# A change to a kernel

A Trainium2 kernel in raw Bass. Each change is traced through the code before it is run; then its result is given, and at the end why.

## The inputs

From the reference program:

~~~python
kernel_name = 'mk_adaln_d1_jaxref_r8_0be8da'
~~~

The reference program's inputs, by name, type and shape:

~~~text
L0_attn_x: float32 [8, 512, 128]
L0_attn_pre_norm_w: float32 [128]
L0_attn_conv_w: float32 [128, 1, 4]
L0_attn_conv_b: float32 [128]
L0_attn_w_a: float32 [128, 128]
L0_attn_w_i: float32 [128, 128]
L0_attn_w_v: float32 [128, 128]
L0_attn_out_proj_w: float32 [128, 128]
L0_attn_decay_bias: float32 [128]
L0_attn_ffn_norm_w: float32 [128]
L0_attn_w_gate_up: float32 [1024, 128]
L0_attn_w_down: float32 [128, 512]
L0_ffn_gamma: float32 [128]
L0_ffn_beta: float32 [128]
L0_ffn_Wr: float32 [128, 8]
L0_ffn_br: float32 [8]
L0_ffn_W1: float32 [8, 128, 512]
L0_ffn_b1: float32 [8, 512]
L0_ffn_W2: float32 [8, 512, 128]
L0_ffn_b2: float32 [8, 128]
L0_c: float32 [8, 128]
L0_wmod: float32 [128, 768]
~~~

## The kernel

This version passes the check below. Parts that the changes do not touch are left out, as marked.

~~~python
import math
from contextlib import ExitStack
import concourse.bass as bass
from concourse import mybir
F32 = mybir.dt.float32
BF16 = mybir.dt.bfloat16
U32 = mybir.dt.uint32
I32 = mybir.dt.int32
ALU = mybir.AluOpType
ACT = mybir.ActivationFunctionType
AX_X = mybir.AxisListType.X
P = 128
CHUNK = 64
TAPS = 4
TOP = 2
WAYS = 2
RING = 8
Y_RING = 4
W1_RING, LAG = 4, 3
LN_EPS = 1e-5
RMS_EPS = 1e-6
A_MIN = 1e-10
LOG_A_MIN = math.log(A_MIN)
OM_MIN = 1e-8
GATE_MIN = 0.25
SA, CA, GA, SB, CB, GB = range(6)
RES, TMP, SCR, CONV, AA, II, OM, LL, CD, EE = range(10)
F_RES, F_TMP, F_SILU, F_XN, F_IN, F_ACT = 0, 1, 2, 4, 5, 6
F_XNT = F_ACT + 3
LN_AT = (0, 2, 2)
def layer_kernel(nc, x, cT, wmod, conv_w, conv_b, pre_w, w_aT, w_iT, w_vT, out_wT, decay_b, ffn_w, w_guT, w_dT,
                 gamma, beta, w_r, b_r, w1, b1_by_feature, w2, b2, ident, scan_mask, iota, partition_id, out):
    B, T, D = x.shape
    E, _, F = w1.shape
    NT = T // P
    TT = B * NT
    G = B // WAYS
    FC = F // P
    GC = w_guT.shape[1] // P // 2
    NC = T // CHUNK
    HALVES = 2
    HT, HB = TT // HALVES, B // HALVES
    HS = -(-((TOP * HT * P + E * (P - 1)) // P) // RING) * RING
    ST = HALVES * HS
    HQ, QN = HS // RING, ST // RING
    assert QN - HQ - 1 == HB
    mods_dram = nc.dram_tensor("mods_scratch", [B, 6 * D], F32, kind="Internal").ap()
    shift_dram = nc.dram_tensor("shift_scratch", [1, E * D], F32, kind="Internal").ap()
    xn_dram = [nc.dram_tensor(f"xn_scratch{h}", [HT * P, D], F32, kind="Internal").ap() for h in range(HALVES)]
    y_dram = [nc.dram_tensor(f"y_scratch{h}", [HS * P, D], F32, kind="Internal").ap() for h in range(HALVES)]
    with ExitStack() as ctx:
        def sb(name, shape, dt=F32):
            return ctx.enter_context(nc.sbuf_tensor(name, shape, dt))
        def sem(name):
            return ctx.enter_context(nc.semaphore(name))
        def sems(name, n):
            return [sem(f"{name}{i}") for i in range(n)]
        banks = [ctx.enter_context(nc.psum_tensor(f"bank{i}", [P, 512], F32)) for i in range(8)]
# ... lines 59 to 98 left out
        before = sb("before", [P, P], BF16)
# ... lines 100 to 113 left out
        def flat(w, a, n, rows=P):
            return work[w][0:rows, a:a + -(-n // T), :].rearrange("p a t -> p (a t)")[:, 0:n]
# ... lines 116 to 179 left out
        DOWN_BANK = (0, 4)
        hr_buf = [buf[:, TMP] for buf in mix_buf]
        def ways(g):
            return () if g is None else range(WAYS)
        def seq(g, p):
            return g * WAYS + p + 1
        def in_rounds(eng, round_of, beside_last=()):
            round_of(0, None, None)
            round_of(1, 0, None)
            with eng.Fori(2, G) as g:
                round_of(g, g - 1, g - 2)
            round_of(None, G - 1, G - 2)
            round_of(None, None, G - 1, beside_last)
        def x_of(g, p):
            return xs[:, bass.ds(g * WAYS + p, 1)].rearrange("p b n d -> p (b n) d")
        def at_place(beside, place):
            if place < len(beside) and beside[place]:
                beside[place]()
        def wait_apart(eng, settled, count, s, value):
            if not isinstance(value, int):
                value = eng.to_reg(value)
            eng.wait_ge(settled, count)
            eng.wait_ge(s, value)
        def after_first(s, n):
            return not isinstance(s, int) or s >= n
        def tiles(ap):
            return ap.rearrange("p (n d) -> p n d", d=D)
        def each_tile(row, n=NT):
            return row.unsqueeze(1).to_broadcast([P, n, row.shape[-1]])
        @block.sync
        def _(sp):
# ... lines 211 to 252 left out
            def store_y(half, q):
                for r in range(RING):
                    sp.wait_ge(y_ready, q * RING + r + 1)
                    sp.dma_start(y_dram[half][bass.ds((q * RING + r - half * HS) * P, P)],
                                 y_sb[r % Y_RING]).then_inc(y_stored[r % Y_RING], 16)
            def store_out(i, h):
                b = i * 2 + h
                sp.wait_ge(out_ready[h], i + 1)
                sp.dma_start(out[bass.ds(b, 1)].rearrange("b t d -> (b t) d").rearrange("(n p) d -> p n d", p=P),
                             tiles(mixed[h])).then_inc(out_stored[h], 16)
            with sp.Fori(0, HQ) as q:
                store_y(0, q)
            store_y(1, HQ)
            with sp.Fori(0, HB // 2) as i:
                for h in range(2):
                    store_y(1, HQ + 1 + i * 2 + h)
                    store_out(i, h)
            with sp.Fori(HB // 2, B // 2) as i:
# ... lines 271 to 275 left out
        def _(pe):
# ... lines 277 to 284 left out
            def turn(src, bank, done):
                for n in range(NT):
                    mm = pe.transpose(banks[bank][:, n * P:(n + 1) * P], src[:, n * P:(n + 1) * P], ident_sb[:])
                mm.then_inc(done, 1)
            def gate_up(g, chunks):
                for p in ways(g):
                    for c in range(GC):
                        if p * GC + c not in chunks:
                            continue
                        pe.wait_ge(hnT_copied, seq(g, p))
                        if p or c >= 2:
                            pe.wait_ge(act_ready, (g * WAYS + p) * GC + c - 1)
                        pe.matmul(banks[4 + 2 * (c % 2)][:], wgu_sb[:, c], turned[p][:],
                                  start=True, stop=True).then_inc(gate_mm, 1)
                        pe.matmul(banks[5 + 2 * (c % 2)][:], wgu_sb[:, GC + c], turned[p][:],
                                  start=True, stop=True).then_inc(up_mm, 1)
            def down(g, p):
                if g is not None:
                    pe.wait_ge(act_ready, (g * WAYS + p) * GC + GC)
                    for n in range(NT):
                        for c in range(GC):
                            mm = pe.matmul(banks[DOWN_BANK[p]][:, n * P:(n + 1) * P],
                                           ffn_buf[p][:, F_ACT + c, n * P:(n + 1) * P],
                                           wd_sb[:, c], start=(c == 0), stop=(c == GC - 1))
                    mm.then_inc(down_mm, 1)
            def turn_group(g, srcs, ready, done, copied):
                for p in ways(g):
                    pe.wait_ge(ready, seq(g, p))
                    if p:
                        pe.wait_ge(copied, seq(g, p - 1))
                    turn(srcs[p], 0, done)
            def round_of(n, a, b, beside=()):
                if b is not None:
                    pe.wait_ge(rows_loaded, 16 * 7)
# ... lines 319 to 326 left out
                gate_up(b, range(GC, GC + 2))
                at_place(beside, 0)
                if a is not None and b is not None:
                    pe.wait_ge(hrT_copied, seq(a, WAYS - 1))
                down(b, 0)
                gate_up(b, range(GC + 2, WAYS * GC))
                down(b, 1)
                at_place(beside, 1)
                for p in ways(a):
                    pe.wait_ge(rec_ready, seq(a, p))
# ... lines 337 to 364 left out
            def ranks(h):
                pe.wait_ge(counts_ready, h + 1)
                pe.wait_ge(*((tokens_ready, h) if h else (x2_ready, B)))
                counts = count_bf[:, h * HT:(h + 1) * HT].rearrange("p t e -> p (t e)")
                pe.matmul(banks[3 - h][:, 0:HT * E], before[:], counts, start=True, stop=True)
                pe.matmul(banks[3 - h][:, HT * E:2 * HT * E], ones_bf[:], counts,
                          start=True, stop=True).then_inc(ranks_mm, 1)
            def table(h):
                to = banks[2 + h][:, 0:2 * HS]
                pe.wait_ge(hot_ready, h + 1)
                pe.matmul(to, ones_bf[:], zeros_bf[:], start=True, stop=False)
                for k in range(TOP):
                    for t in range(HT):
                        pe.matmul(to, hot_slot[:, k, t], token_part[:, k, t].rearrange("p a s -> p (a s)"),
                                  start=False, stop=False)
                pe.matmul(to, ones_bf[:], zeros_bf[:], start=False, stop=True).then_inc(table_full, 1)
            def shift_products():
                pe.wait_ge(b1_relu_ready, 1)
                pe.wait_ge(expert_w_loaded, 32)
                for e in range(E):
                    half, at = divmod(e * D, 512)
                    for c in range(FC):
                        mm = pe.matmul(banks[5 + half][0:1, at:at + D], b1_relu[:, e * FC + c:e * FC + c + 1],
                                       w2_sb[:, e, c], start=(c == 0), stop=(c == FC - 1))
                mm.then_inc(shift_mm, 1)
            def first_table():
                table(0)
                shift_products()
            in_rounds(pe, round_of, (lambda: ranks(0), first_table))
            pe.wait_ge(experts_ready, 1)
            pe.wait_ge(shift_ready, 1)
            def turn_x(pair, par, r):
                s = (pair * 2 + par) * RING + r
                pe.wait_ge(x_gathered[par][r], pair * 16 + 16)
                if after_first(s, 2):
                    pe.wait_ge(xT_copied, s - 1)
                pe.transpose(banks[4 + r % 2][:, 0:P], x_slots[par][r], ident_sb[:]).then_inc(xT_mm, 1)
            def expert(s):
                return pe.value_load(expert_of[0:1, bass.ds(s, 1)], min_val=0, max_val=E - 1)
            def first(pair, par, r):
                s = (pair * 2 + par) * RING + r
                pe.wait_ge(xT_copied, s + 1)
                pe.wait_ge(w1_placed, s + 1)
                if after_first(s, 2):
                    pe.wait_ge(hT_ready, s - 1)
                for c in range(FC):
                    mm = pe.matmul(banks[r % 2][:, c * P:(c + 1) * P], w1_now[r % W1_RING][:, c * P:(c + 1) * P],
                                   xT_sb[r % 2], start=True, stop=True)
                mm.then_inc(hT_mm, 1)
            def second(pair, par, r):
                s = (pair * 2 + par) * RING + r
                e = expert(s)
                pe.wait_ge(hT_ready, s + 1)
                if after_first(s, 2):
                    pe.wait_ge(y_ready, s - 1)
                for c in range(FC):
                    mm = pe.matmul(banks[6 + r % 2][:, 0:D], hT_sb[r % 2][:, c * P:(c + 1) * P],
                                   w2_sb[:, bass.ds(e, 1), c].rearrange("p e d -> p (e d)"),
                                   start=(c == 0), stop=(c == FC - 1))
                mm.then_inc(y_mm, 1)
            def pass_of(s):
                return s // (2 * RING), s // RING % 2, s % RING
# ... lines 427 to 434 left out
            pe.wait_ge(experts_ready, 2)
            with pe.Fori(1, QN // 2) as pair:
                for s in range(2 * RING):
                    for lag, stage in enumerate(stages):
                        before_it, par, r = pass_of(s - lag)
                        stage(pair + before_it if before_it else pair, par, r)
            for s in range(ST, ST + 2):
                for lag, stage in enumerate(stages):
# ... lines 443 to 445 left out
        def _(act):
# ... lines 447 to 452 left out
            def mean_square(g, k, src, ready):
                for p in ways(g):
                    act.wait_ge(ready, seq(g, p))
                    for n in range(NT):
                        ins = nc.scalar.activation(tiles(mix_buf[p][:, (TMP, EE)[k]])[:, n], tiles(src[p])[:, n], ACT.Square,
                                                   scale=D ** -0.5, accum_out=sumsq[k * WAYS + p][:, n:n + 1])
                    ins.then_inc(rms_sum[k], 1)
            def over_rms(g, k, src, done):
                for p in ways(g):
                    act.wait_ge(rms_rstd[k], seq(g, p))
                    for n in range(NT):
                        ins = nc.scalar.activation(tiles(hr_buf[p])[:, n], tiles(src[p])[:, n], ACT.Copy,
                                                   scale=rstd[k * WAYS + p][:, n:n + 1])
                    ins.then_inc(done, 1)
            def silu(g, chunks):
                for p in ways(g):
                    for c in range(GC):
                        if p * GC + c not in chunks:
                            continue
                        act.wait_ge(gate_mm, (g * WAYS + p) * GC + c + 1)
                        if c >= 2:
                            act.wait_ge(act_ready, (g * WAYS + p) * GC + c - 1)
                        nc.scalar.activation(ffn_buf[p][:, F_SILU + c % 2], banks[4 + 2 * (c % 2)][:],
                                             ACT.Silu).then_inc(silu_ready, 1)
            h0, x2 = [h[:] for h in h_next], [buf[:, F_IN] for buf in ffn_buf]
            def round_of(n, a, b, beside=()):
                at_place(beside, 0)
                silu(b, range(2, GC))
                for p in ways(a):
# ... lines 482 to 502 left out
                for p in range(WAYS):
                    silu(b, range(GC + 2 + p, GC + 3 + p))
                    if a is not None:
# ... lines 506 to 508 left out
                        nc.scalar.activation(buf[:, CD], buf[:, CD], ACT.Exp).then_inc(decay, 1)
                at_place(beside, 1)
                mean_square(n, 0, h0, h_ready)
                over_rms(n, 0, h0, hr_ready)
# ... lines 513 to 531 left out
            def softmax_exp(h):
                at = slice(h * HT, (h + 1) * HT)
                act.wait_ge(shifted, h + 1)
                nc.scalar.activation(probs[:, at], probs[:, at], ACT.Exp).then_inc(exp_ready, 1)
            def first_softmax():
                softmax_exp(0)
            def relu_b1():
                act.wait_ge(rows_loaded, 16 * 7)
                act.wait_ge(xg_ready, B)
                nc.scalar.activation(b1_relu, b1_cols[:].rearrange("p e c -> p (e c)"),
                                     ACT.Relu).then_inc(b1_relu_ready, 1)
            in_rounds(act, round_of, (first_softmax, relu_b1))
            softmax_exp(1)
            def copy_x(q, r):
                act.wait_ge(xT_mm, q * RING + r + 1)
                nc.scalar.copy(xT_sb[r % 2], banks[4 + r % 2][:, 0:P]).then_inc(xT_copied, 1)
            def relu_h(q, r):
                s = q * RING + r
                e = act.value_load(expert_of[0:1, bass.ds(s, 1)], min_val=0, max_val=E - 1)
                act.wait_ge(hT_mm, s + 1)
                for c in range(FC):
                    at = slice(c * P, (c + 1) * P)
                    ins = nc.scalar.activation(hT_sb[r % 2][:, at], banks[r % 2][:, at], ACT.Relu,
                                               bias=b1_cols[:, bass.ds(e, 1), c])
                ins.then_inc(hT_ready, 1)
            act.wait_ge(experts_ready, 1)
            for s in range(2 * RING):
                copy_x(*divmod(s, RING))
                if s >= 1:
                    relu_h(*divmod(s - 1, RING))
            act.wait_ge(experts_ready, 2)
            with act.Fori(2, QN) as q:
                for r in range(RING):
                    copy_x(q, r)
                    relu_h(q if r >= 1 else q - 1, (r - 1) % RING)
            relu_h(QN - 1, RING - 1)
        @block.vector
        def _(dve):
# ... lines 570 to 613 left out
            def centred(g, k, src, dst, row_scale):
                for p in ways(g):
                    dve.wait_ge(ln_mv[k], seq(g, p))
                    for n in range(NT):
                        ins = nc.vector.scalar_tensor_tensor(
                            out=tiles(dst(p))[:, n], in0=src(p)[:, n], scalar=mv[LN_AT[k] * WAYS + p][:, n, 0:1],
                            in1=row_scale(p), op0=ALU.subtract, op1=ALU.mult)
                    ins.then_inc(xhat[k], 1)
            def shifted_rows(g, k, dst, row_shift):
                for p in ways(g):
                    dve.wait_ge(ln_rstd[k], seq(g, p))
                    dve.wait_ge(xhat[k], seq(g, p))
                    for n in range(NT):
                        h = tiles(dst(p))[:, n]
                        ins = nc.vector.scalar_tensor_tensor(
                            out=h, in0=h, scalar=rstd[LN_AT[k] * WAYS + p][:, n:n + 1], in1=row_shift(p),
                            op0=ALU.mult, op1=ALU.add)
                    ins.then_inc((h_ready, h2_ready, xn_ready)[k], 1)
            def row(g, p, k):
                return mods[:, bass.ds(g * WAYS + p, 1), k].rearrange("p b d -> p (b d)")
            def gated(g, chunks):
                for p in ways(g):
                    for c in range(GC):
                        if p * GC + c not in chunks:
                            continue
                        dve.wait_ge(silu_ready, (g * WAYS + p) * GC + c + 1)
                        dve.wait_ge(up_mm, (g * WAYS + p) * GC + c + 1)
                        nc.vector.tensor_tensor(ffn_buf[p][:, F_ACT + c], banks[5 + 2 * (c % 2)][:],
                                                ffn_buf[p][:, F_SILU + c % 2], ALU.mult).then_inc(act_ready, 1)
            def feed_out(g, p):
                if g is None:
                    return
                part = tiles(ffn_buf[p][:, F_RES])
                dve.wait_ge(down_mm, seq(g, p))
                dve.wait_ge(h2_free, seq(g, p))
                nc.vector.tensor_tensor(part, tiles(banks[DOWN_BANK[p]][:]),
                                        mods[:, bass.ds(g * WAYS + p, 1), GA].to_broadcast([P, NT, D]),
                                        ALU.mult).then_inc(ffn_gated, 1)
                dve.wait_ge(xg_ready, seq(g, p))
                dve.wait_ge(ffn_gated, seq(g, p))
                nc.vector.tensor_tensor(x_of(g, p), x_of(g, p), part, ALU.add).then_inc(x1_ready, 1)
            def h0(p):
                return h_next[p][:]
            def h2(p):
                return ffn_buf[p][:, F_RES]
            def xn(p):
                return ffn_buf[p][:, F_XN]
            def round_of(n, a, b, beside=()):
                gated(b, range(2))
                at_place(beside, 0)
                for k in range(TAPS):
                    for p in ways(a):
                        y, tap = mix_buf[p][:, CONV], taps[:, TAPS - 1 - k:TAPS - k]
                        h = padded[p][:, TAPS - 1 - k:TAPS - 1 - k + T]
                        if k == 0:
                            dve.wait_ge(hrT_copied, seq(a, p))
                            ins = nc.vector.tensor_scalar(y, h, tap, convb_sb[:], ALU.mult, ALU.add)
                        else:
                            dve.wait_ge(conv_step, (a * TAPS + k - 1) * WAYS + p + 1)
                            ins = nc.vector.scalar_tensor_tensor(out=y, in0=h, scalar=tap, in1=y, op0=ALU.mult,
                                                                 op1=ALU.add)
                        ins.then_inc(conv_step, 1)
                gated(b, range(2, GC))
                at_place(beside, 1)
                stats_of(n, 0, lambda p: x_of(n, p), lambda p: (x_loaded[p], n * 16 + 16))
                for p in ways(a):
                    buf = mix_buf[p]
                    dve.wait_ge(a_ready, seq(a, p))
                    nc.vector.tensor_scalar(buf[:, LL], buf[:, AA], A_MIN, None, ALU.max).then_inc(a_clip, 1)
                    dve.wait_ge(a_sq, seq(a, p))
                    nc.vector.tensor_scalar(buf[:, OM], buf[:, OM], -1.0, -OM_MIN, ALU.add,
                                            ALU.min).then_inc(one_minus, 1)
                    dve.wait_ge(i_ready, seq(a, p))
                    dve.wait_ge(lin_v, seq(a, p))
                    nc.vector.tensor_tensor(buf[:, II], buf[:, II], banks[3][:], ALU.mult).then_inc(iv_ready, 1)
                gated(b, range(GC, GC + 1))
                at_place(beside, 2)
                for p in ways(n):
                    dve.wait_ge(mods_loaded[p], n * 16 + 16)
                if a is not None:
                    dve.wait_ge(res_kept, seq(a, WAYS - 1))
                centred(n, 0, lambda p: x_of(n, p), h0, lambda p: row(n, p, CA))
                gated(b, range(GC + 1, GC + 2))
                at_place(beside, 3)
                for p in ways(a):
                    dve.wait_ge(log_a, seq(a, p))
                    nc.vector.tensor_tensor_scan(mix_buf[p][:, CD], mask_sb[:], mix_buf[p][:, LL], 0.0, ALU.mult,
                                                 ALU.add).then_inc(log_decay, 1)
                for p in ways(a):
                    dve.wait_ge(log_decay, seq(a, p))
                    nc.vector.tensor_scalar(mix_buf[p][:, EE], mix_buf[p][:, CD], LOG_A_MIN, None,
                                            ALU.max).then_inc(log_clip, 1)
                shifted_rows(n, 0, h0, lambda p: row(n, p, SA))
                feed_out(b, 0)
                gated(b, range(GC + 2, GC + 3))
                at_place(beside, 4)
                for p in ways(a):
                    dve.wait_ge(inv_decay, seq(a, p))
                    dve.wait_ge(u_ready, seq(a, p))
                    nc.vector.tensor_tensor(mix_buf[p][:, EE], mix_buf[p][:, EE], mix_buf[p][:, II],
                                            ALU.mult).then_inc(w_ready, 1)
                gated(b, range(GC + 3, WAYS * GC))
                at_place(beside, 5)
                for p in ways(a):
                    dve.wait_ge(w_ready, seq(a, p))
                    nc.vector.tensor_tensor_scan(mix_buf[p][:, LL], mask_sb[:], mix_buf[p][:, EE], 0.0, ALU.mult,
                                                 ALU.add).then_inc(csum_ready, 1)
                for p in ways(a):
                    dve.wait_ge(csum_ready, seq(a, p))
                    dve.wait_ge(decay, seq(a, p))
                    nc.vector.tensor_tensor(end_in[p][:], mix_buf[p][:, CD, CHUNK - 1::CHUNK],
                                            mix_buf[p][:, LL, CHUNK - 1::CHUNK], ALU.mult).then_inc(ends_ready, 1)
                for p in ways(a):
                    dve.wait_ge(ends_ready, seq(a, p))
                    nc.vector.tensor_tensor_scan(state[p][:, 1:], mix_buf[p][:, CD, CHUNK - 1::CHUNK], end_in[p][:],
                                                 0.0, ALU.mult, ALU.add).then_inc(state_ready, 1)
                for p in ways(a):
                    dve.wait_ge(state_ready, seq(a, p))
                    in_chunks = mix_buf[p][:, LL].rearrange("p (c t) -> p c t", t=CHUNK)
                    nc.vector.tensor_tensor(in_chunks, in_chunks,
                                            state[p][:, 0:NC].unsqueeze(2).to_broadcast([P, NC, CHUNK]),
                                            ALU.add).then_inc(with_state, 1)
                stats_of(b, 1, lambda p: x_of(b, p), lambda p: (x1_ready, seq(b, p)), (0,))
                at_place(beside, 6)
                feed_out(b, 1)
                for p in ways(a):
                    dve.wait_ge(proj_mm, seq(a, p))
                    dve.wait_ge(res_kept, seq(a, p))
                    nc.vector.tensor_tensor(ffn_buf[p][:, F_IN], banks[3 - p][:], mix_buf[p][:, RES],
                                            ALU.add).then_inc(x2_ready, 1)
                stats_of(b, 1, lambda p: x_of(b, p), lambda p: (x1_ready, seq(b, p)), (1,))
                centred(b, 1, lambda p: x_of(b, p), h2, lambda p: row(b, p, CB))
                at_place(beside, 7)
                shifted_rows(b, 1, h2, lambda p: row(b, p, SB))
                stats_of(b, 2, lambda p: tiles(h2(p)), lambda p: (h2_ready, seq(b, p)))
                if b is not None:
                    dve.wait_ge(rows_loaded, 16 * 7)
                for p in ways(b):
                    dve.wait_ge(xn_free[p], b * 16 + 16)
                centred(b, 2, lambda p: tiles(h2(p)), xn, lambda p: gamma_row[:])
                shifted_rows(b, 2, xn, lambda p: beta_row[:])
                at_place(beside, 8)
            steps = [0]
            def link(ins):
                steps[0] += 1
                ins.then_inc(dve_step, 1)
                dve.wait_ge(dve_step, steps[0])
            def part_of(h):
                return slice(h * HT, (h + 1) * HT)
            def routing_constants():
                nc.vector.tensor_copy(tile_no[:], iota_sb[:, 0:HT])
                nc.vector.memset(ones_bf[:], 1.0)
                nc.vector.memset(zeros_bf[:], 0.0)
                nc.vector.tensor_scalar(before[:], iota_sb[:], part_sb[:], None, ALU.is_gt)
                link(nc.vector.memset(tile_mask[:], 1.0))
                link(nc.vector.memset(tile_mask[:, :, 0:1], 0.0))
            def softmax(h):
                logits = probs[:, part_of(h)]
                row_m, row_s = row_max[:, part_of(h)], row_sum[:, part_of(h)]
                dve.wait_ge(logits_ready, (h + 1) * G // HALVES)
                link(nc.vector.tensor_tensor(logits, logits, br_row[:].unsqueeze(1).to_broadcast([P, HT, E]), ALU.add))
                link(nc.vector.tensor_reduce(row_m, logits, AX_X, ALU.max))
                nc.vector.tensor_tensor(logits, logits, row_m.unsqueeze(2).to_broadcast([P, HT, E]),
                                        ALU.subtract).then_inc(shifted, 1)
                dve.wait_ge(exp_ready, h + 1)
                link(nc.vector.tensor_reduce(row_s, logits, AX_X, ALU.add))
                link(nc.vector.reciprocal(row_s, row_s))
                link(nc.vector.tensor_tensor(logits, logits, row_s.unsqueeze(2).to_broadcast([P, HT, E]), ALU.mult))
            def best_of(h):
                for t in range(h * HT, (h + 1) * HT):
                    ins = nc.vector.max(best[:, t], probs[:, t])
                link(ins)
                for t in range(h * HT, (h + 1) * HT):
                    ins = nc.vector.max_index(best_at[:, t], best[:, t], probs[:, t])
                link(ins)
            def choose(h):
                dve.wait_ge(xg_ready, B)
                link(nc.vector.tensor_copy(at_f[:, :, part_of(h)], best_at[:, part_of(h), 0:TOP].rearrange("p t k -> p k t")))
                for k in range(TOP):
                    ins = nc.vector.tensor_tensor(chosen[:, k], iota_sb[:, 0:E].unsqueeze(1).to_broadcast([P, HT, E]),
                                                  at_f[:, k, part_of(h)].unsqueeze(2).to_broadcast([P, HT, E]),
                                                  ALU.is_equal)
                link(ins)
                nc.vector.tensor_tensor(count_bf[:, part_of(h)], chosen[:, 0], chosen[:, 1],
                                        ALU.add).then_inc(counts_ready, 1)
            def tile_ends(h):
                one_row = "p e t -> p (e t)"
                dve.wait_ge(ranks_mm, h + 1)
                link(nc.vector.tensor_copy(tile_sum[:].rearrange("p e t -> p t e"),
                                           banks[3 - h][:, HT * E:2 * HT * E].rearrange("p (t e) -> p t e", e=E)))
                link(nc.vector.tensor_tensor_scan(tile_end[:].rearrange(one_row), tile_mask[:].rearrange(one_row),
                                                  tile_sum[:].rearrange(one_row), 0.0, ALU.mult, ALU.add))
            def starts(h):
                link(nc.vector.tensor_scalar(cap_i[:, h], tile_end[:, :, HT - 1], float(P - 1), None, ALU.add))
                link(nc.vector.tensor_scalar(cap_r[:, h], cap_i[:, h], -P, None, ALU.bitwise_and))
                link(nc.vector.tensor_copy(cap_f[:, h], cap_r[:, h]))
                link(nc.vector.tensor_tensor_scan(cap_end[:, h], tile_mask[:, 0, 1:1 + E], cap_f[:, h], 0.0, ALU.mult,
                                                  ALU.add))
                link(nc.vector.tensor_tensor(cap_start[:, h], cap_end[:, h], cap_f[:, h], ALU.subtract))
            def slots(h):
                link(nc.vector.tensor_tensor(tile_end[:], tile_end[:], tile_sum[:], ALU.subtract))
                link(nc.vector.tensor_tensor(tile_end[:], tile_end[:], cap_start[:, h].unsqueeze(2).to_broadcast([P, E, HT]),
                                             ALU.add))
                link(nc.vector.tensor_tensor(rank, banks[3 - h][:, 0:HT * E].rearrange("p (t e) -> p t e", e=E),
                                             tile_end[:].rearrange("p e t -> p t e"), ALU.add))
            def positions(h):
                at = part_of(h)
                for k in range(TOP):
                    ins = nc.vector.tensor_tensor(picked[:, k], chosen[:, k], rank, ALU.mult)
                link(ins)
                link(nc.vector.tensor_reduce(pos_f[:, :, at], picked, AX_X, ALU.add))
                link(nc.vector.tensor_copy(pos[:, :, at], pos_f[:, :, at]))
                nc.vector.tensor_scalar(low_u[:, :, at], pos[:, :, at], P - 1, None, ALU.bitwise_and)
                link(nc.vector.tensor_scalar(high_u[:, :, at], pos[:, :, at], P.bit_length() - 1, None,
                                             ALU.logical_shift_right))
                nc.vector.tensor_copy(low_f[:, :, at], low_u[:, :, at])
                link(nc.vector.tensor_copy(high_f[:, :, at], high_u[:, :, at]))
            def hot_slots(h, k):
                if h and not k:
                    dve.wait_ge(table_full, h)
                nc.vector.tensor_tensor(hot_slot[:, k], iota_sb[:].unsqueeze(1).to_broadcast([P, HT, P]),
                                        low_f[:, k, part_of(h)].unsqueeze(2).to_broadcast([P, HT, P]), ALU.is_equal)
            def hot_tiles(h):
                for k in range(TOP):
                    ins = nc.vector.tensor_tensor(
                        hot_tile[:, k], iota_sb[:, 0:HS].unsqueeze(1).to_broadcast([P, HT, HS]),
                        high_f[:, k, part_of(h)].unsqueeze(2).to_broadcast([P, HT, HS]), ALU.is_equal)
                link(ins)
                for k in range(TOP):
                    nc.vector.tensor_scalar(token_part[:, k, :, 0], hot_tile[:, k], part_sb[:], None, ALU.mult)
                    ins = nc.vector.tensor_tensor(token_part[:, k, :, 1], hot_tile[:, k],
                                                  tile_no[:].unsqueeze(2).to_broadcast([P, HT, HS]), ALU.mult)
                ins.then_inc(hot_ready, 1)
            def tokens(h):
                at = slice(h * HS, (h + 1) * HS)
                dve.wait_ge(table_full, h + 1)
                link(nc.vector.tensor_scalar(token_f[:, at], banks[2 + h][:, HS:2 * HS], float(P), None, ALU.mult))
                nc.vector.tensor_tensor(token_of[:, at], banks[2 + h][:, 0:HS], token_f[:, at],
                                        ALU.add).then_inc(tokens_ready, 1)
            def tile_experts(h):
                link(nc.vector.tensor_scalar(tile_start, iota_sb[0:1, 0:HS], float(P), None, ALU.mult))
                link(nc.vector.tensor_tensor(tile_cmp, cap_end[0:1, h].unsqueeze(1).to_broadcast([1, HS, E]),
                                             tile_start.unsqueeze(2).to_broadcast([1, HS, E]), ALU.is_le))
                link(nc.vector.tensor_reduce(expert_f, tile_cmp, AX_X, ALU.add))
                link(nc.vector.tensor_scalar(expert_c, expert_f, float(E - 1), None, ALU.min))
                nc.vector.tensor_copy(expert_of[:, h * HS:(h + 1) * HS], expert_c).then_inc(experts_ready, 1)
            def shifts():
                dve.wait_ge(shift_mm, 1)
                dve.wait_ge(b2_loaded, 16)
                for half in range(E * D // 512):
                    at = slice(half * 512, (half + 1) * 512)
                    link(nc.vector.tensor_tensor(csum[:, at], banks[5 + half][0:1, :], b2_small[:, at], ALU.add))
                link(nc.vector.tensor_reduce(ctot, csum.rearrange("p (e d) -> p d e", d=D), AX_X, ALU.add))
                link(nc.vector.tensor_tensor(csum, b2_small[:], csum, ALU.subtract))
                nc.vector.tensor_tensor(csum.rearrange("p (e d) -> p e d", d=D), csum.rearrange("p (e d) -> p e d", d=D),
                                        ctot.unsqueeze(1).to_broadcast([1, E, D]), ALU.add).then_inc(shift_ready, 1)
            def first_place():
                routing_constants()
                softmax(0)
            def first_ends():
                tile_ends(0)
                starts(0)
            def first_slots():
                slots(0)
                positions(0)
            def first_tiles():
                hot_slots(0, 1)
                hot_tiles(0)
            def first_tokens():
                tokens(0)
                tile_experts(0)
            in_rounds(dve, round_of, (first_place, lambda: best_of(0), lambda: choose(0), first_ends, first_slots,
                                      lambda: hot_slots(0, 0), first_tiles, first_tokens, shifts))
            def expert(s):
                return dve.value_load(expert_of[0:1, bass.ds(s, 1)], min_val=0, max_val=E - 1)
            def place_w1(q, r):
                s = q * RING + r
                e = expert(s)
                if after_first(s, W1_RING):
                    dve.wait_ge(hT_mm, s + 1 - W1_RING)
                nc.vector.tensor_copy(w1_now[r % W1_RING],
                                      w1_sb[:, bass.ds(e, 1)].rearrange("p e f -> p (e f)")).then_inc(w1_placed, 1)
                return e
            def add_shift(q, r, e):
                s = q * RING + r
                dve.wait_ge(y_mm, s + 1)
                if not after_first(s, 1):
                    dve.wait_ge(shift_loaded, 16)
                    dve.wait_ge(base_ready, B)
                    for p in range(WAYS):
                        dve.wait_ge(xn_free[p], 16 * (G + 1))
                if after_first(s, Y_RING):
                    dve.wait_ge(y_stored[r % Y_RING], (q * (RING // Y_RING) + r // Y_RING) * 16)
                nc.vector.tensor_tensor(y_sb[r % Y_RING], banks[6 + r % 2][:, 0:D],
                                        shift_rows[:, bass.ds(e, 1)].rearrange("p e d -> p (e d)"),
                                        ALU.add).then_inc(y_ready, 1)
            def weigh_first(i, h):
                b = i * 2 + h
                dve.wait_ge(y_gathered[0][h], (i + 1) * (NT * 16))
                dve.wait_ge(out_stored[h], (i + 1) * 16)
                for n in range(NT):
                    ins = nc.vector.tensor_scalar(tiles(mixed[h])[:, n], tiles(y_got[h][0])[:, n],
                                                  best[:, bass.ds(b * NT + n, 1), 0], None, ALU.mult)
                ins.then_inc(mix_first[h], 1)
            def add_second(i, h):
                b = i * 2 + h
                dve.wait_ge(mix_first[h], i + 1)
                dve.wait_ge(y_gathered[1][h], (i + 1) * (NT * 16))
                for n in range(NT):
                    ins = nc.vector.scalar_tensor_tensor(
                        out=tiles(mixed[h])[:, n], in0=tiles(y_got[h][1])[:, n],
                        scalar=best[:, bass.ds(b * NT + n, 1), 1], in1=tiles(mixed[h])[:, n], op0=ALU.mult,
                        op1=ALU.add)
                ins.then_inc(mix_both[h], 1)
            def gate(i, h):
                dve.wait_ge(mix_both[h], i + 2)
                nc.vector.tensor_tensor(tiles(mixed[h]), tiles(mixed[h]),
                                        mods[:, bass.ds(i * 2 + h, 1), GB].to_broadcast([P, NT, D]),
                                        ALU.mult).then_inc(mix_gated[h], 1)
            def add_base(i, h):
                dve.wait_ge(mix_gated[h], i + 1)
                nc.vector.tensor_tensor(tiles(mixed[h]), tiles(mixed[h]),
                                        xs[:, bass.ds(i * 2 + h, 1)].rearrange("p b n d -> p (b n) d"),
                                        ALU.add).then_inc(out_ready[h], 1)
            mix_steps = (weigh_first, add_second, gate, add_base)
            def ring_pass(q, beside=()):
                experts = []
                for r in range(RING):
                    experts.append(place_w1(q, r))
                    if r >= LAG:
                        add_shift(q, r - LAG, experts[r - LAG])
                    elif after_first(q, 1):
                        add_shift(q - 1, r - LAG + RING, expert(q * RING + r - LAG))
                    at_place(beside, r)
            ring_pass(0, (lambda: softmax(1), lambda: best_of(1), lambda: choose(1), None, lambda: tile_ends(1),
                          lambda: starts(1), lambda: slots(1), lambda: positions(1)))
            ring_pass(1, (lambda: tile_experts(1), lambda: hot_slots(1, 0), None, lambda: hot_slots(1, 1),
                          None, lambda: hot_tiles(1)))
            tokens(1)
            with dve.Fori(2, HQ + 1) as q:
                ring_pass(q)
            with dve.Fori(0, HB // 2) as i:
                for h in range(2):
                    ring_pass(HQ + 1 + i * 2 + h, [
                        (lambda step=mix_steps[r // 2]: step(i, h)) if r % 2 else None for r in range(RING)])
            for r in range(RING - LAG, RING):
                add_shift(QN - 1, r, expert((QN - 1) * RING + r))
            with dve.Fori(HB // 2, B // 2) as i:
                for h in range(2):
                    for step in mix_steps:
                        step(i, h)
        @block.gpsimd
        def _(pool):
            pool.wait_ge(consts_set, 1)
            def inverse_root(g, part, src, eps, start, mid, done):
                for p in ways(g):
                    at = part * WAYS + p
                    pool.wait_ge(start, seq(g, p))
                    nc.gpsimd.tensor_tensor(var_eps[at][:], src[at], eps[:], ALU.add).then_inc(mid, 1)
                for p in ways(g):
                    at = part * WAYS + p
                    pool.wait_ge(mid, seq(g, p))
                    nc.gpsimd.tensor_tensor(rstd[at][:], var_eps[at][:], neg_half[:], ALU.pow).then_inc(done, 1)
            def layer_norm(g, k):
                inverse_root(g, LN_AT[k], [m[:, :, 1] for m in mv], ln_eps, ln_mv[k], ln_var[k], ln_rstd[k])
            def rms_norm(g, k):
                inverse_root(g, k, [m[:] for m in sumsq], rms_eps, rms_sum[k], rms_var[k], rms_rstd[k])
            def row(g, p, k):
                return mods[:, bass.ds(g * WAYS + p, 1), k].to_broadcast([P, NT, D])
            def round_of(n, a, b, beside=()):
                layer_norm(n, 0)
                for p in ways(a):
                    pool.wait_ge(scale_in, seq(a, p))
                    pool.wait_ge(iv_ready, seq(a, p))
                    nc.gpsimd.tensor_tensor(mix_buf[p][:, II], mix_buf[p][:, II], mix_buf[p][:, OM],
                                            ALU.mult).then_inc(u_ready, 1)
                for p in ways(a):
                    pool.wait_ge(with_state, seq(a, p))
                    pool.wait_ge(decay, seq(a, p))
                    nc.gpsimd.tensor_tensor(mix_buf[p][:, AA], mix_buf[p][:, LL], mix_buf[p][:, CD],
                                            ALU.mult).then_inc(rec_ready, 1)
                rms_norm(n, 0)
                rms_norm(a, 1)
                layer_norm(b, 1)
                at_place(beside, 0)
                layer_norm(b, 2)
                at_place(beside, 1)
                for p in ways(b):
                    pool.wait_ge(h2_ready, seq(b, p))
                    nc.gpsimd.tensor_tensor(tiles(ffn_buf[p][:, F_TMP]), tiles(ffn_buf[p][:, F_RES]), row(b, p, GB),
                                            ALU.mult).then_inc(h2_free, 1)
                for p in ways(b):
                    wait_apart(pool, consts_set, 1, h2_free, seq(b, p) + WAYS)
                    nc.gpsimd.tensor_tensor(x_of(b, p), x_of(b, p), tiles(ffn_buf[p][:, F_TMP]),
                                            ALU.add).then_inc(base_ready, 1)
                for p in ways(a):
                    pool.wait_ge(x2_ready, seq(a, p))
                    nc.gpsimd.tensor_tensor(tiles(mix_buf[p][:, II]), tiles(ffn_buf[p][:, F_IN]), row(a, p, GA),
                                            ALU.mult).then_inc(x2_gated, 1)
                for p in ways(a):
                    wait_apart(pool, consts_set, 1, x2_gated, seq(a, p))
                    nc.gpsimd.tensor_tensor(x_of(a, p), x_of(a, p), tiles(mix_buf[p][:, II]),
                                            ALU.add).then_inc(xg_ready, 1)
            half = RING // 2
            def gather_x(half_no, pair, par, h):
                q = pair * 2 + par
                at, gathered = x_at[:, par, h], x_gathered[par][h * half:(h + 1) * half]
                if after_first(q, 2):
                    for r in range(half):
                        pool.wait_ge(gathered[r], pair * 16)
                    pool.wait_ge(xT_mm, (q - 2) * RING + (h + 1) * half)
                nc.gpsimd.tensor_copy(at, token_of[:, bass.ds(q * RING + h * half, half)]).then_inc(x_at_ready, 1)
                wait_apart(pool, tokens_ready, 1, x_at_ready, q * 2 + h + 1)
                for r in range(half):
                    pool.indirect_dma_start(
                        x_slots[par][h * half + r], None, xn_dram[half_no],
                        bass.IndirectOffsetOnAxis(ap=at[:, r:r + 1], axis=0)).then_inc(gathered[r], 16)
            def first_rows():
                pool.wait_ge(tokens_ready, 1)
                for p in range(WAYS):
                    pool.wait_ge(xn_free[p], 16 * (G // 2 + 1))
                gather_x(0, 0, 0, 0)
            in_rounds(pool, round_of, (first_rows, lambda: gather_x(0, 0, 0, 1)))
            def gather_y(half_no, i, h, k):
                at = y_at[:, h]
                if k == 0:
                    pool.wait_ge(mix_both[h], i + 1)
                    nc.gpsimd.tensor_copy(at.rearrange("p (k n) -> p k n", k=TOP),
                                          pos[:, :, bass.ds((i * 2 + h) * NT, NT)]).then_inc(pos_at_ready[h], 1)
                    wait_apart(pool, tokens_ready, 1, pos_at_ready[h], i + 1)
                for n in range(NT):
                    pool.indirect_dma_start(
                        tiles(y_got[h][k])[:, n], None, y_dram[half_no],
                        bass.IndirectOffsetOnAxis(ap=at[:, k * NT + n:k * NT + n + 1], axis=0)
                    ).then_inc(y_gathered[k][h], 16)
            pool.wait_ge(xn_ready, B)
            pool.wait_ge(base_ready, B)
            for h in range(2):
                gather_x(0, 0, 1, h)
            with pool.Fori(1, HQ // 2) as pair:
                for par in range(2):
                    for h in range(2):
                        gather_x(0, pair, par, h)
            if HQ % 2:
                for h in range(2):
                    gather_x(0, HQ // 2, 0, h)
            pool.wait_ge(tokens_ready, 2)
            for p in range(WAYS):
                pool.wait_ge(xn_free[p], 16 * (G + 1))
            for q in range(HQ, HQ + 2):
                for h in range(2):
                    gather_x(1, *divmod(q, 2), h)
            for r in range(Y_RING):
                pool.wait_ge(y_stored[r], (HS // Y_RING) * 16)
            for b in range(HB):
                for k in range(TOP):
                    gather_y(0, *divmod(b, 2), k)
                if HQ + 2 + b < QN:
                    for h in range(2):
                        gather_x(1, *divmod(HQ + 2 + b, 2), h)
            for r in range(Y_RING):
                pool.wait_ge(y_stored[r], (ST // Y_RING) * 16)
            with pool.Fori(HB // 2, B // 2) as i:
                for h in range(2):
                    for k in range(TOP):
                        gather_y(1, i, h, k)
def kernel(**inputs):
    import numpy as _np
    import concourse.bacc as _bacc
    from concourse.bass_utils import run_bass_kernel_spmd as _run
    def a(name):
        return _np.asarray(inputs["L0_" + name])
    def rows(v, n):
        return v.reshape(n, -1)
    w1, w2, b1 = a("ffn_W1"), a("ffn_W2"), a("ffn_b1")
    E, D, F = w1.shape
    T = a("attn_x").shape[1]
    arrays = {
        "x": a("attn_x"),
        "cT": a("c").T,
        "wmod": a("wmod"),
        "conv_w": a("attn_conv_w")[:, 0, :],
        "conv_b": rows(a("attn_conv_b"), D),
        "pre_w": rows(a("attn_pre_norm_w"), D),
        "w_aT": a("attn_w_a").T,
        "w_iT": a("attn_w_i").T,
        "w_vT": a("attn_w_v").T,
        "out_wT": a("attn_out_proj_w").T,
        "decay_b": rows(a("attn_decay_bias"), D),
        "ffn_w": rows(a("attn_ffn_norm_w"), D),
        "w_guT": a("attn_w_gate_up").T,
        "w_dT": a("attn_w_down").T.reshape(-1, P, D).transpose(1, 0, 2),
        "gamma": rows(a("ffn_gamma"), 1),
        "beta": rows(a("ffn_beta"), 1),
        "w_r": a("ffn_Wr"),
        "b_r": rows(a("ffn_br"), 1),
        "w1": w1,
        "b1_by_feature": b1.reshape(E, F // P, P).transpose(2, 0, 1),
        "w2": w2.reshape(E, F // P, P, D).transpose(2, 0, 1, 3),
        "b2": rows(a("ffn_b2"), 1),
        "ident": _np.eye(P, dtype=_np.float32),
        "scan_mask": (_np.arange(T) % CHUNK != 0).astype(_np.float32).reshape(1, T),
        "iota": _np.arange(P, dtype=_np.float32).reshape(1, P),
        "partition_id": _np.arange(P, dtype=_np.float32).reshape(P, 1),
    }
    nc = _bacc.Bacc("TRN2", target_bir_lowering=False, num_devices=1)
    given, aps = {}, {}
    for name, v in arrays.items():
        v = _np.ascontiguousarray(v)
        given[f"in_{name}"] = v
        aps[name] = nc.dram_tensor(f"in_{name}", v.shape, mybir.dt.from_np(v.dtype), kind="ExternalInput").ap()
    shape = a("attn_x").shape
    aps["out"] = nc.dram_tensor("out_0", shape, F32, kind="ExternalOutput").ap()
    layer_kernel(nc, **aps)
    r = _run(nc, [given], core_ids=[0])
    return r.results[0]["out_0"]
~~~

## The check

Each version is built for the chip and then run in the instruction-level simulator with its race detector on. The run must end, and the outputs must be finite and agree with the reference within bounds. A version can fail by a data race, a semaphore race, a deadlock, NaN or inf, wrong values, a read of memory that it has not written, or a refusal by the build. The simulator fills memory that was never written with NaN and refuses most reads of bytes that still belong to an earlier tile.

## Change 1, to the kernel above

~~~diff
--- before.py
+++ after.py
@@ -877,13 +877,13 @@
                 slots(0)
                 positions(0)
             def first_tiles():
-                hot_slots(0, 1)
                 hot_tiles(0)
             def first_tokens():
                 tokens(0)
                 tile_experts(0)
+                shifts()
             in_rounds(dve, round_of, (first_place, lambda: best_of(0), lambda: choose(0), first_ends, first_slots,
-                                      lambda: hot_slots(0, 0), first_tiles, first_tokens, shifts))
+                                      lambda: hot_slots(0, 0), lambda: hot_slots(0, 1), first_tiles, first_tokens))
             def expert(s):
                 return dve.value_load(expert_of[0:1, bass.ds(s, 1)], min_val=0, max_val=E - 1)
             def place_w1(q, r):
@@ -955,7 +955,7 @@
             with dve.Fori(0, HB // 2) as i:
                 for h in range(2):
                     ring_pass(HQ + 1 + i * 2 + h, [
-                        (lambda step=mix_steps[r // 2]: step(i, h)) if r % 2 else None for r in range(RING)])
+                        (lambda step=mix_steps[r - 4]: step(i, h)) if r >= 4 else None for r in range(RING)])
             for r in range(RING - LAG, RING):
                 add_shift(QN - 1, r, expert((QN - 1) * RING + r))
             with dve.Fori(HB // 2, B // 2) as i:
@@ -1068,9 +1068,8 @@
             for b in range(HB):
                 for k in range(TOP):
                     gather_y(0, *divmod(b, 2), k)
-                if HQ + 2 + b < QN:
-                    for h in range(2):
-                        gather_x(1, *divmod(HQ + 2 + b, 2), h)
+                    if HQ + 2 + b < QN:
+                        gather_x(1, *divmod(HQ + 2 + b, 2), k)
             for r in range(Y_RING):
                 pool.wait_ge(y_stored[r], (ST // Y_RING) * 16)
             with pool.Fori(HB // 2, B // 2) as i:
~~~

### Trace

**Step 1, the hunks.**
- Hunk 1a: `hot_slots(0, 1)` leaves `first_tiles` and gets its own entry, at index 6. It touches `hot_slot[:, 1]`, `low_f`, `iota_sb`.
- Hunk 1b: `first_tiles` (now only `hot_tiles(0)`) moves from place 6 to 7. It touches `hot_tile`, `token_part`, `hot_ready`.
- Hunk 1c: `first_tokens` moves from place 7 to 8, with `shifts()` appended, which was already at 8. It touches banks 2, 5 and up, `table_full`, `tokens_ready`, `experts_ready`, `shift_ready`.
- Hunk 2: the mix steps run at r = 4, 5, 6, 7 in place of 1, 3, 5, 7.
- Hunk 3: the second-half `gather_x` calls interleave with `gather_y`, with `k` as the half index.

**Step 2, list length.** The new tuple holds indices 0 to 8: first_place, best_of, choose, first_ends, first_slots, hot_slots(0,0), hot_slots(0,1), first_tiles, first_tokens. `round_of` on the vector engine calls places 0 to 8, so nothing is dropped.

**Step 3, is `hot_slots(0, 1)` early enough and ordered?** It reads `low_f`, written at place 4 by `positions(0)`, whose last `link(...)` waits on `dve_step`. PE reads `hot_slot` after `pe.wait_ge(hot_ready, h + 1)`. The increment is on the last instruction of `hot_tiles(0)` at place 7, behind a `link` that follows both hot_slots calls on the same queue. `if h and not k` adds no wait for h = 0. This closes.

**Step 4, does PE reach `table(0)` and can DVE reach place 7?** In the last round n = a = None and b = G-1. PE calls `first_table` at place 1, after `down(b, 1)`. DVE between places 6 and 7 runs `feed_out(b, 1)`, which needs `down_mm` from that earlier `down`, then `stats_of(b, 1, ...)` and `centred(b, 1, ...)`, which waits on `ln_mv[1]`. The body of `stats_of` is left out. None of the printed waits needs `table_full`, so `hot_ready` can reach 1 and `table_full` can follow.

**Step 5, who waits for `tokens_ready` in this same round?** The pool passes `(first_rows, lambda: gather_x(0, 0, 0, 1))`. Its `round_of` orders: `layer_norm(b, 1)`, `at_place(beside, 0)`, `layer_norm(b, 2)`, `at_place(beside, 1)`. `in_rounds` gives `beside_last` only to `round_of(None, None, G - 1, beside_last)`. So `first_rows` runs between the two layer norms of group G-1, and begins with `pool.wait_ge(tokens_ready, 1)`.

**Step 6, when does DVE now raise `tokens_ready`?** The increment is in `tokens(h)`, and the first call is `tokens(0)` at place 8. Before place 8 DVE runs `shifted_rows(b, 1, h2, ...)`, `stats_of(b, 2, ...)`, the `xn_free` waits, `centred(b, 2, ...)`, and `shifted_rows(b, 2, xn, ...)`. The last starts with `dve.wait_ge(ln_rstd[k], seq(g, p))` for k = 2. For p = 0 the value is (G-1)·2 + 1 = 2G-1.

**Step 7, can `ln_rstd[2]` reach 2G-1 otherwise?** Pool's `layer_norm(g, 2)` increments it through `inverse_root(..., ln_rstd[k])`, once per way. Groups 0 to G-2 give 2(G-1) = 2G-2. The next increment comes from `layer_norm(G-1, 2)`, which stands behind `first_rows`. The value therefore stays at 2G-2, DVE waits, `tokens(0)` is not issued, and `tokens_ready` stays 0. Pool waits for 1. In the earlier order `tokens(0)` was at place 7, ahead of both `shifted_rows` calls, so the cycle did not exist.

**Step 8, could another engine break it?** `tokens(1)` is later on the DVE queue. ACT's printed code raises neither semaphore. Each engine takes its own instruction stream, and the Trainium skill's overview says engines synchronise only through semaphores. No timing changes the outcome.

**Step 9, hunk 2, briefly.** `mix_steps[r - 4]` for r = 4..7 gives indices 0 to 3, in the same order. `add_base` is still at r = 7, so `out_ready` comes where it did. `gate` still waits for `mix_both[h]` at i + 2. The default argument binds each step. Closed.

**Step 10, hunk 3, briefly.** For b = 0: y k=0, x(HQ+2, 0), y k=1, x(HQ+2, 1). `x_at_ready` is still met in order, at q·2 + 1 then q·2 + 2. Could y k=1 wait on its own consumer? `gather_x` waits `xT_mm` for ring q-2 = HQ, while `add_second` for b = 0 runs at r = 5 of ring HQ+1, after ring HQ's transposes. In the middle and last trips q-2 = HQ+b stands one ring behind in the same way, and `HQ + 2 + b < QN` stops the last. No cycle there.

**Step 11, weighing.** Steps 5 to 7 give a two-party cycle in the last mixing round: pool holds `layer_norm(G-1, 2)` behind `tokens_ready`, and DVE holds `tokens(0)` behind `ln_rstd[2]`. It holds on every schedule and precedes the code of hunks 2 and 3. No printed line gives an earlier race. The forecast is that the run stops there in a deadlock.

Verdict before the run: it deadlocks (chance of passing: 2 in 100).

### Result

The version deadlocked.

~~~text
DeadlockException: Deadlock detected!
simulate(): machine quiescent with 18 timeline(s) still parked — deadlock:
  Core 0: DVE waits for PL, PL waits for DVE.
  The program has branches, so an instruction said to be still to come may never run.
  Core 0: DVE is stuck at I-5387 (EventSemaphore, just before kernel.py:628): ln_rstd2 (Sem131) is 6 and must be >= 7. PL I-7666 (TensorTens
~~~

## Trying a fix

Steps 5 to 7 found it: DVE needs `ln_rstd2` at 7 and sees 6, the trace's 2G-1 and 2G-2 with G = 4. The cut message's PL is the pool behind `tokens_ready`. `tokens(0)` must again precede `shifted_rows(b, 2, ...)`; place 7 does, without reordering the pool.

~~~diff
--- before.py
+++ after.py
@@ -879,10 +879,8 @@
             def first_tiles():
                 hot_tiles(0)
-            def first_tokens():
                 tokens(0)
                 tile_experts(0)
-                shifts()
             in_rounds(dve, round_of, (first_place, lambda: best_of(0), lambda: choose(0), first_ends, first_slots,
-                                      lambda: hot_slots(0, 0), lambda: hot_slots(0, 1), first_tiles, first_tokens))
+                                      lambda: hot_slots(0, 0), lambda: hot_slots(0, 1), first_tiles, shifts))
             def expert(s):
                 return dve.value_load(expert_of[0:1, bass.ds(s, 1)], min_val=0, max_val=E - 1)
~~~

At place 7 `hot_tiles(0)` raises `hot_ready`, PE can fill the table, and `tokens(0)` frees the pool before DVE needs `ln_rstd[2]`. `hot_slots(0, 1)` keeps its own place and `shifts` stays at place 8. The new risk is scratch shared with left-out lines when `hot_tiles(0)` runs after `centred(b, 1, ...)`. Hunks 2 and 3, not reached before, could hide a second fault, but their printed waits close. Chance of passing: 88 in 100.

The patched version passed the check.

The pass confirms that the run gets beyond the last mixing round with `tokens(0)` at place 7; the patched version was not run on a chip. The patch cures the cycle. It gives up the later place of `first_tokens` and the joining of `shifts()` to it, and `tokens(0)` now waits for `table_full` directly behind `hot_tiles(0)`, with no DVE work between. Hunks 2 and 3 were run to the end together with hunk 1 as patched. The failing run's message is cut before it names the pool's wait; that this wait is for `tokens_ready` is read from the code and borne out by the pass. The layout of the scratch named as a risk is left out, so only the pass speaks for it.

## Why change 1 failed

The deciding rule is queue order: an engine issues its queue in order, so a wait placed ahead of the increment that its partner needs closes a cycle when the partner's own increment, the one waited for, stands behind the partner's wait.

Change 1 was not run on a chip, but it would hang there too: the Trainium skill's hang guide lists unsatisfiable waits as a cause.

The trace in hindsight. The forecast was right, and steps 5 to 7 decided it.

The failing run also settles that DVE got past places 6 and 7 to the `ln_rstd[2]` wait, which step 4 could only argue because `stats_of` is left out. That run stopped before the code of hunks 2 and 3 of change 1. The patched version keeps both and passes, which bears out steps 9 and 10 in the simulator. Step 8 named only ACT; the printed lines of PE and SP raise neither semaphore either, but lines of all three engines are left out. No second fault showed.

To carry over. When work carrying a semaphore increment is moved later on one engine's queue, list the waits it now stands behind, and check that none of them can be met only by an instruction that itself stands behind a wait for that increment, directly on one engine or through a chain of several. Do this in the final round too, where only one group is left.
